# A change to a kernel

A Trainium2 kernel in raw Bass. Each change is traced through the code before it is run; then its result is given, and at the end why.

## The inputs

From the reference program:

~~~python
kernel_name = 'mk_gnn_resnorm_d4_gnn_r8_47f09b'
~~~

The reference program's inputs, by name, type and shape:

~~~text
x: float32 [6250, 128]
src: int32 [100000]
dst: int32 [100000]
edge_attr_64: float32 [100000, 64]
edge_weight: float32 [100000]
L0_gnn_w1: float32 [128, 128]
L0_gnn_b1: float32 [128]
L0_gnn_w2: float32 [128, 128]
L0_gnn_b2: float32 [128]
L1_gnn_hyperedge_weight: float32 [2500]
L1_gnn_W: float32 [128, 128]
L1_gnn_b: float32 [128]
L3_gnn_Wh_w: float32 [64, 128]
L3_gnn_Wh_b: float32 [128]
L3_gnn_Wn_w: float32 [256, 128]
L3_gnn_Wn_b: float32 [128]
L3_gnn_w_e: float32 [128, 1]
L3_gnn_ft_w: float32 [128, 128]
L3_gnn_ft_b: float32 [128]
~~~

## The kernel

This version passes the check below. Parts that the changes do not touch are left out, as marked.

~~~python
import concourse.bass as bass
from concourse import mybir
from contextlib import ExitStack, contextmanager
FP32 = mybir.dt.float32
FP16 = mybir.dt.float16
BF16 = mybir.dt.bfloat16
I32 = mybir.dt.int32
ALU = mybir.AluOpType
ACT = mybir.ActivationFunctionType
AX = mybir.AxisListType
P = 128
N, D = 6250, 128
E, DE = 100000, 64
M = 2500
NB = -(-N // P)
NP = NB * P
U = 16
HALF = U // 2
NI = -(-E // (P * U))
NT = NI * U
FULL = E // P
REST = E - FULL * P
CH = -(-NT // P)
# ... lines 24 to 27 left out
BT = -(-(FULL + 1 + NB) // U3) * U3
ROW = DE + 4
MB = -(-M // P)
MH = M - (MB - 1) * P
NH = N - (NB - 1) * P
PAD = 30000.0
LOW = -3.0e38
Q3 = 8
G = 4
RG = U // G
NG = NT // G
META = 4
# ... lines 40 to 45 stand in the diff
NM = BT // UM + NB + 1
LIST = 400
assert NT % G == 0 and BT % META == 0
assert Q3 == 2 * G and U3 // G % RG == 0
assert NI == NB
assert (P - 1) * NT + SPLIT * U == E and 0 < SPLIT < NI
assert M <= KW <= NB * P and (NB - 1) % CR == 0 and (NB - 1) % 2 == 0 and 3 * NB * NK <= BT and 2 * NM <= BT
class Names:
    pass
@contextmanager
def phase(nc, name, semaphores):
    made, S = [], {}
    for s in semaphores.split():
        base, _, n = s.partition("*")
        got = [nc.alloc_semaphore(f"{name}_{base}{k if n else ''}") for k in range(int(n or 1))]
        made += got
        S[base] = got if n else got[0]
    with nc.Block() as block:
        yield S, block
    nc.clear_and_free_semaphores(made)
    nc.all_engine_barrier()
def hold(eng, sem, value):
    eng.wait_ge(sem, value)
    eng.nop(nofuse=True)
def chain(eng, sem):
    count = [0]
    def step(ins):
        count[0] += 1
        ins.then_inc(sem, 1)
        eng.wait_ge(sem, count[0])
    return step
def window_starts(nc, engine, m, at, count, most=PARK):
    return nc.values_load_multi_w_load_instructions(m.startI[0:1, bass.ds(at, count)], engines=[engine], min_val=0, max_val=most,
                                                    skip_runtime_bounds_check_because="clamped to it")[1]
def node_view(dram, rows, width=D):
    return dram[0:rows, :].rearrange("(b p) d -> p b d", p=P)
def prepare(nc, m, a):
# ... lines 83 to 87 left out
    whole, rest = (P - 1) * NT, E - (P - 1) * NT
    with phase(nc, "prepare", "filled loaded_edges loaded_rows counted loaded_x loaded_w iota dve hw_row consts nat transposed evacuated "
# ... lines 90 to 94 left out
        def _(sp):
# ... lines 96 to 100 left out
            for t, e in ((rowI[0], a.src), (rowI[1], a.dst), (m.ew, a.ew)):
                sp.dma_start(t[0:P - 1, 0:NT], e[0:whole].rearrange("(p t) -> p t", t=NT)).then_inc(S["loaded_rows"], 16)
# ... lines 103 to 118 left out
            for i in range(BT // U):
                sp.dma_start(a.bucketed[i * U * P:(i + 1) * U * P, :].rearrange("(t p) d -> p t d", p=P),
                             m.erow[:, 0:U, :]).then_inc(S["prefilled"], 16)
            sp.wait_ge(S["scaled"], 1)
            sp.dma_start(node_view(a.table, NP), m.t[:, :, :]).then_inc(S["stored"], 16)
            sp.wait_ge(S["stored"], 16)
# ... lines 125 to 127 left out
        def _(act):
            act.dma_start(m.hwrow[:, 0:M], a.hw.rearrange("(o n) -> o n", o=1).broadcast_to([P, M])).then_inc(S["hw_row"], 16)
# ... lines 130 to 133 left out
            act.wait_ge(S["degree"], 1)
            nc.scalar.activation(m.dinv[:, :], m.deg[:, :], ACT.Sqrt).then_inc(S["root"], 1)
        @block.gpsimd
        def _(pool):
            nc.gpsimd.iota(m.iotaI[:, :], pattern=[[1, P]], base=0, channel_multiplier=0).then_inc(S["iota"], 1)
            nc.gpsimd.iota(m.pidxI[:, :], pattern=[[0, 1]], base=0, channel_multiplier=1).then_inc(S["iota"], 1)
            nc.gpsimd.iota(m.tI[:, :], pattern=[[1, BT]], base=0, channel_multiplier=0).then_inc(S["iota"], 1)
            nc.gpsimd.memset(m.erow[:, :, :], 0.0).then_inc(S["fill"], 1)
            pool.wait_ge(S["fill"], 1)
            nc.gpsimd.memset(m.erow[:, :, DE + 2:DE + 3], -1.0).then_inc(S["fill"], 1)
            nc.gpsimd.memset(m.erow[:, :, DE + 1:DE + 2], float(N)).then_inc(S["fill"], 1)
            nc.gpsimd.memset(m.agg[:, :], 0.0).then_inc(S["fill"], 1)
        @block.vector
        def _(v):
# ... lines 148 to 153 left out
            V.memset(m.ew[:, 0:NT], 0.0).then_inc(S["filled"], 1)
# ... lines 155 to 160 left out
            v.wait_ge(S["iota"], 3)
# ... lines 162 to 166 left out
            V.tensor_scalar(m.tri[:, :], m.iota[:, :], m.pidx[:, 0:1], None, ALU.is_gt).then_inc(S["consts"], 1)
# ... lines 168 to 175 left out
            V.tensor_scalar(m.tmin[:, :], m.tmin[:, :], float(PARK), None, ALU.min).then_inc(S["span_ready"], 1)
# ... lines 177 to 227 left out
                V.tensor_scalar(m.tabs[:, 0:NT], m.shi, m.iota[:, b], None, ALU.is_equal, ALU.add, accum_out=m.cnt[:, b]).then_inc(S["counted"], 1)
# ... lines 229 to 240 left out
            V.tensor_scalar(m.deg[:, :], m.ps[:, 7, 0:NB], 1.0, None, ALU.add).then_inc(S["degree"], 1)
# ... lines 242 to 247 left out
        def _(pe):
            T = nc.tensor
# ... lines 250 to 278 left out
    off, NQ = m.off, U // G
# ... lines 280 to 286 left out
            def body(t0, n):
                for q in range(NQ):
                    act.wait_ge(S["used"], n * NQ + q + 1)
                    nc.scalar.copy(m.idx[:, G * q:G * q + G], idx[:, bass.ds(t0 + G * q, G)]).then_inc(S["idx_ready"], 1)
# ... lines 291 to 293 left out
            def body(t0, n):
                for q in range(NQ):
                    hold(pool, S["idx_ready"], n * NQ + q + 1)
                    for k in range(G * q, G * q + G):
                        nc.gpsimd.indirect_dma_start(g[:, k, :], None, table,
                                                     bass.IndirectOffsetOnAxis(m.idx[:, k:k + 1], 0)).then_inc(S["landed"][k], 16)
# ... lines 300 to 302 left out
            pe.sem_inc(S["used"], NQ)
            def body(t0, n):
                for k in range(U):
                    q, e = k // G, k % G
                    if e == 0:
                        pe.wait_ge(S["onehot"], n * NQ + q + 1)
                        pe.wait_ge(S["added"], t0 + G * q + G)
                    pe.wait_ge(S["landed"][k], t0 + 16)
                    last = nc.tensor.matmul(m.ps[:, q, e * P:(e + 1) * P], g[:, k, :], m.oh[:, k, :], start=True, stop=True)
                    if e == G - 1:
                        last.then_inc(S["used"], 1)
# ... lines 314 to 326 left out
            def body(t0, n):
                start = window_starts(nc, mybir.EngineType.DVE, m, t0, U)
                for q in range(NQ):
                    v.wait_ge(S["used"], n * NQ + q + 1 + NQ)
                    onehots(t0 + U, q)
                    for e in range(G):
                        v.wait_ge(S["added"], t0 + G * q + e + U)
                        w = m.agg[:, bass.ds(start[G * q + e], WIN)]
                        V.tensor_tensor(w, w, m.ps[:, q, e * P:(e + 1) * P], ALU.add).then_inc(S["added"], 1)
# ... lines 336 to 340 left out
        for at, t in m.crow[j]:
# ... lines 342 to 348 left out
def dense_step(nc, pe, m, S, j, k, count, first=False):
# ... lines 350 to 357 left out
def hop(nc, m, a, name):
    off, NQ, NS = m.off, U // G, 2
    g = m.gather[:, 0:U * D].rearrange("p (t d) -> p t d", d=D)
    sums = [m.ps[:, NK + q, 0:P] for q in range(NS)]
    with phase(nc, name, f"landed*{U} idx_ready used onehot added round dve tables row*{CR} row_free dense") as (S, block):
# ... lines 363 to 366 left out
        def loops(eng, body, head=None):
# ... lines 368 to 379 left out
            def body(t0, n, at):
                for q in range(NQ):
                    act.wait_ge(S["used"], n * NQ + q + 1)
                    nc.scalar.copy(m.idx[:, G * q:G * q + G], m.src[:, bass.ds(t0 + G * q, G)]).then_inc(S["idx_ready"], 1)
# ... lines 384 to 386 left out
            def body(t0, n, at):
                for q in range(NQ):
                    hold(pool, S["idx_ready"], n * NQ + q + 1)
                    for k in range(G * q, G * q + G):
                        nc.gpsimd.indirect_dma_start(g[:, k, :], None, a.table,
                                                     bass.IndirectOffsetOnAxis(m.idx[:, k:k + 1], 0)).then_inc(S["landed"][k], 16)
            loops(pool, body)
        @block.tensor
        def _(pe):
            pe.sem_inc(S["used"], NQ)
            pe.sem_inc(S["row_free"], CR)
            def sparse(n, made, between):
                for k in range(U):
# ... lines 400 to 405 left out
                    if e == G - 1:
                        last.then_inc(S["used"], 1)
# ... lines 408 to 426 left out
        def _(v):
            V = nc.vector
            v.sem_inc(S["added"], NS)
# ... lines 430 to 438 left out
            def head(r, n, i0):
                gs = m.glast[:, :]
                V.tensor_scalar(gs, m.gstart[:, :], m.shift[:, 0:1], float(PARK), ALU.add, ALU.min).then_inc(S["round"], 1)
# ... lines 442 to 445 left out
                V.tensor_scalar(m.shift[:, :], m.shift[:, :], float(WIN), None, ALU.add).then_inc(S["round"], 1)
                hold(v, S["round"], r * 4 + 4)
                for q in range(NQ):
                    v.wait_ge(S["used"], n * NQ + q + 1)
                    onehots(i0 * U, q)
            def body(t0, n, at):
                start = window_starts(nc, mybir.EngineType.DVE, m, at, NQ)
                for q in range(NQ):
                    v.wait_ge(S["used"], n * NQ + q + 1 + NQ)
                    onehots(t0 + U, q)
                    v.wait_ge(S["added"], n * NQ + q + NS)
                    w = m.agg[:, bass.ds(start[q], WIN)]
                    V.tensor_tensor(w, w, sums[q % NS], ALU.add).then_inc(S["added"], 1)
# ... lines 459 to 465 left out
def hyperedges(nc, m, a):
    with phase(nc, "hyperedges", f"row*{CR} row_free dense copied") as (S, block):
# ... lines 468 to 471 left out
        def _(pe):
            pe.sem_inc(S["row_free"], CR)
# ... lines 474 to 487 left out
def members(nc, m, a):
    NQ = GM
    g = m.gather[:, 0:UM * D].rearrange("p (t d) -> p t d", d=D)
    with phase(nc, "members", f"landed*{UM} idx_ready used onehot added dve away") as (S, block):
# ... lines 492 to 497 left out
        def _(act):
            def body(n):
                lo = first_tile(act, n)
                for q in range(NQ):
                    act.wait_ge(S["used"], n * NQ + q + 1)
                    nc.scalar.copy(m.idx[:, G * q:G * q + G], m.dst[:, bass.ds(lo + G * q, G)]).then_inc(S["idx_ready"], 1)
            loop(act, body)
        @block.gpsimd
        def _(pool):
            def body(n):
                for q in range(NQ):
                    hold(pool, S["idx_ready"], n * NQ + q + 1)
                    for k in range(G * q, G * q + G):
                        nc.gpsimd.indirect_dma_start(g[:, k, :], None, a.table,
                                                     bass.IndirectOffsetOnAxis(m.idx[:, k:k + 1], 0)).then_inc(S["landed"][k], 16)
            loop(pool, body)
        @block.tensor
        def _(pe):
            pe.sem_inc(S["used"], NQ)
            def body(n):
                for k in range(UM):
                    q, e = k // G, k % G
                    if e == 0:
                        pe.wait_ge(S["onehot"], n * NQ + q + 1)
                        pe.wait_ge(S["added"], n * NQ + q + 1)
                    pe.wait_ge(S["landed"][k], n * 16 + 16)
                    last = nc.tensor.matmul(m.ps[:, q, 0:P], g[:, k, :], m.oh[:, k, :], start=e == 0, stop=e == G - 1)
                    if e == G - 1:
                        last.then_inc(S["used"], 1)
            loop(pe, body)
        @block.vector
        def _(v):
            V, step = nc.vector, chain(v, S["dve"])
            v.sem_inc(S["added"], NQ)
            step(V.tensor_copy(m.ps[:, 7, 512 - P:512], m.iota[:, :]))
            def onehots(n, first):
                lo = first_tile(v, n)
                V.tensor_scalar(m.offm[:, 0:UM], m.srcm[:, bass.ds(lo, UM)], m.winF[:, bass.ds(n, 1)], None, ALU.subtract).then_inc(S["away"], 1)
# ... lines 536 to 539 left out
            for q in range(NQ):
                v.wait_ge(S["used"], q + 1)
                make(q)
            def body(n):
                start = v.value_load(m.startI[0:1, bass.ds(n + NM, 1)], min_val=0, max_val=PARK)
                v.wait_ge(S["onehot"], n * NQ + NQ)
                make = onehots(n + 1, False)
                for q in range(NQ):
                    v.wait_ge(S["used"], n * NQ + q + 1 + NQ)
                    make(q)
                    v.wait_ge(S["added"], n * NQ + q + NQ)
                    w = m.agg[:, bass.ds(start, WIN)]
                    V.tensor_tensor(w, w, m.ps[:, q, 0:P], ALU.add).then_inc(S["added"], 1)
            loop(v, body)
def bucket_starts(nc, m):
    with phase(nc, "starts", "dve cnt_in_psum ends ends_in_psum ranked") as (S, block):
        @block.vector
        def _(v):
# ... lines 558 to 560 left out
            step(V.tensor_scalar(m.bF[:, :], m.bI[:, :], float(P - 1), None, ALU.add))
            step(V.tensor_copy(m.bI[:, :], m.bF[:, :]))
            step(V.tensor_scalar(m.bI[:, :], m.bI[:, :], 7, None, ALU.arith_shift_right))
            step(V.tensor_copy(m.bF[:, :], m.bI[:, :]))
            step(V.tensor_tensor_scan(m.ends[:, :], m.ones[:, 0:1].to_broadcast([P, NB]), m.bF[:, :], 0.0, ALU.mult, ALU.add))
            step(V.tensor_tensor(m.bF[:, :], m.ends[:, :], m.bF[:, :], ALU.subtract))
            step(V.tensor_copy(m.fac[:, :], m.bF[:, :]))
            step(V.tensor_scalar(m.bF[:, :], m.bF[:, :], float(P), -1.0, ALU.mult, ALU.add))
            step(V.tensor_tensor(m.first[:, :], m.bF[:, :], m.ps[:, 1, 0:NB], ALU.add))
            for col, u, sh in ((2, U, 4),):
                step(V.tensor_scalar(m.small[0:1, col:col + 1], m.ends[0:1, NB - 1:NB], float(u - 1), None, ALU.add))
                step(V.tensor_copy(m.smallI[0:1, col:col + 1], m.small[0:1, col:col + 1]))
                step(V.tensor_scalar(m.smallI[0:1, col:col + 1], m.smallI[0:1, col:col + 1], sh, None, ALU.arith_shift_right))
            V.tensor_copy(m.bF[:, :], m.ends[:, :]).then_inc(S["ends"], 1)
# ... lines 575 to 581 stand in the diff
                V.tensor_scalar(mask, m.shi, m.iota[:, b], None, ALU.is_equal).then_inc(S["ranked"], 1)
                v.wait_ge(S["ranked"], i * 3 + 1)
                V.tensor_tensor_scan(m.cum, m.ones[:, 0:1].to_broadcast([P, NT]), mask, m.first[:, b], ALU.mult, ALU.add).then_inc(S["ranked"], 1)
                hold(v, S["ranked"], i * 3 + 2)
                V.copy_predicated(m.rank[:, 0:NT], mask.bitcast(I32), m.cum).then_inc(S["ranked"], 1)
                v.wait_ge(S["ranked"], i * 3 + 3)
        @block.tensor
        def _(pe):
            nc.tensor.matmul(m.ps[:, 0, 0:NB], m.ones[:, :], m.cnt[:, :], start=True, stop=True).then_inc(S["cnt_in_psum"], 1)
            nc.tensor.matmul(m.ps[:, 1, 0:NB], m.tri[:, :], m.cnt[:, :], start=True, stop=True).then_inc(S["cnt_in_psum"], 1)
            pe.wait_ge(S["ends"], 1)
            nc.tensor.transpose(m.ps[0:NB, 2, 0:P], m.bF[:, :], m.ident[:, :]).then_inc(S["ends_in_psum"], 1)
            nc.tensor.transpose(m.ps[0:NB, 3, 0:P], m.fac[:, :], m.ident[:, :]).then_inc(S["ends_in_psum"], 1)
def bucket_edges(nc, m, a):
    NQ, QT = 4, U // 4
    lo = m.gather[:, 0:U * P].rearrange("p (t n) -> p t n", n=P)
    hi = m.cumhi
    with phase(nc, "bucket", f"attr*{NQ} meta*{NQ} idx_ready scattered*{U} ready used_half weighed dve started") as (S, block):
        rows = bass.AP(tensor=a.attr.tensor, offset=0, ap=[[NT * DE, P], [DE, NT], [1, DE]])
        @block.sync
        def _(sp):
            def quarter(i, q, n):
                t0 = QT * q
                sp.dma_start(m.erow[0:n, t0:t0 + QT, 0:DE], rows[0:n, bass.ds(i * U + t0, QT), :]).then_inc(S["attr"][q], 16)
            for q in range(NQ):
                quarter(0, q, P)
            for first, end, n in ((1, SPLIT, P), (SPLIT, NI, P - 1)):
                with sp.Fori(first, end) as i:
                    for q in range(NQ):
                        for k in range(QT * q, QT * q + QT):
                            hold(sp, S["scattered"][k], i * 16)
                        quarter(i, q, n)
            for k in range(U):
                sp.wait_ge(S["scattered"][k], NI * 16)
        @block.scalar
        def _(act):
            def body(i):
                for h in range(2):
                    for q in (2 * h, 2 * h + 1):
                        if not (isinstance(i, int) and i == 0):
                            for k in range(QT * q, QT * q + QT):
                                act.wait_ge(S["scattered"][k], i * 16)
                    nc.scalar.copy(m.idx[:, h * HALF:(h + 1) * HALF], m.rank[:, bass.ds(i * U + h * HALF, HALF)]).then_inc(S["idx_ready"], 1)
                    for q in (2 * h, 2 * h + 1):
                        c4, r4 = bass.ds(i * U + q * QT, QT), m.erow[:, QT * q:QT * q + QT, :]
                        nc.scalar.copy(r4[:, :, DE], m.ew[:, c4]).then_inc(S["meta"][q], 1)
                        nc.scalar.copy(r4[:, :, DE + 1], m.dst2[:, c4]).then_inc(S["meta"][q], 1)
                        nc.scalar.copy(r4[:, :, DE + 2], m.src2[:, c4]).then_inc(S["meta"][q], 1)
            body(0)
            with act.Fori(1, NI) as i:
# ... lines 632 to 646 stand in the diff
            v.sem_inc(S["used_half"], 2)
            with v.Fori(0, NI) as i:
                for h in range(2):
                    v.wait_ge(S["used_half"], i * 2 + h + 1)
                    cols = bass.ds(i * U + h * HALF, HALF)
                    hh = hi[:, h * HALF:(h + 1) * HALF, :]
                    V.tensor_tensor(hh, m.shi[:, cols].unsqueeze(2).to_broadcast([P, HALF, NB]),
                                    m.iota[:, 0:NB].unsqueeze(1).to_broadcast([P, HALF, NB]), ALU.is_equal).then_inc(S["weighed"], 1)
                    v.wait_ge(S["weighed"], i * 2 + h + 1)
                    V.tensor_tensor(hh, hh, m.himask[:, cols].unsqueeze(2).to_broadcast([P, HALF, NB]), ALU.mult).then_inc(S["ready"], 1)
                    for k in range(HALF):
                        V.tensor_scalar(lo[:, h * HALF + k, :], m.iota[:, :], m.slo[:, bass.ds(i * U + h * HALF + k, 1)],
                                        None, ALU.is_equal).then_inc(S["ready"], 1)
            v.wait_ge(S["used_half"], 2 * NI + 3)
            step(V.tensor_copy(m.chi[:, :], m.ps[:, 7, 0:NB]))
        @block.tensor
        def _(pe):
            nc.tensor.matmul(m.ps[:, 7, 0:NB], m.zerof[:, :], m.zerof[:, 0:NB], start=True, stop=False).then_inc(S["started"], 1)
            with pe.Fori(0, NI) as i:
                for h in range(2):
                    for k in range(HALF):
                        pe.wait_ge(S["ready"], i * 2 * (HALF + 1) + h * (HALF + 1) + k + 2)
                        last = nc.tensor.matmul(m.ps[:, 7, 0:NB], lo[:, h * HALF + k, :], hi[:, h * HALF + k, :],
# ... lines 670 to 676 left out
def agg_blocks(nc, m, name, blocks, ub, rhs, use, after, store, clear=True, extra=None):
    slots = m.gather[:, 0:ub * P].rearrange("p (j n) -> p j n", n=P)
    with phase(nc, name, "slot in_psum emptied dve done stored cleared") as (S, block):
        @block.scalar
        def _(act):
            with act.Fori(0, blocks // ub) as i:
# ... lines 683 to 686 left out
        def _(pe):
            pe.sem_inc(S["in_psum"], ub)
            pe.sem_inc(S["emptied"], ub)
            with pe.Fori(0, blocks // ub) as i:
                for j in range(ub):
                    pe.wait_ge(S["slot"], i * ub + j + 1)
                    pe.wait_ge(S["emptied"], i * ub + j + 1)
# ... lines 694 to 698 left out
        def _(v):
            step = chain(v, S["dve"])
            with v.Fori(0, blocks // ub) as i:
                for j in range(ub):
                    v.wait_ge(S["in_psum"], i * ub + j + 1 + ub)
                    use(v, i * ub + j, m.ps[:, j, 0:P]).then_inc(S["emptied"], 1)
            v.wait_ge(S["emptied"], blocks + ub)
            after(v, step)
            v.sem_inc(S["done"], 1)
# ... lines 708 to 712 left out
        if store:
            @block.sync
            def _(sp):
                sp.wait_ge(S["done"], 1)
                for k, (dst, src) in enumerate(store):
                    sp.dma_start(dst, src).then_inc(S["stored"], 16)
                sp.wait_ge(S["stored"], 16 * len(store))
def row_blocks(nc, m, name, rows, rhs, width, use, before, after, hidden=None):
    v3 = lambda k: m.gather[:, k * UB * P:(k + 1) * UB * P].rearrange("p (j n) -> p j n", n=P)
    row, col, hid = v3(0), v3(1), v3(2)
    with phase(nc, name, "rows_ok row turned col hid_psum hid out emptied_t emptied_h emptied dve") as (S, block):
        def free(eng, sem, i, j):
            eng.wait_ge(sem, i * UB + j + (2 if j == 0 else 1))
        @block.scalar
        def _(act):
            act.wait_ge(S["rows_ok"], 1)
            with act.Fori(0, NB // UB) as i:
                for j in range(UB):
                    act.wait_ge(S["turned"], i * UB + j + 1)
                    nc.scalar.copy(row[:, j, :], rows[:, bass.ds(i * UB + j, 1), :].rearrange("p o d -> p (o d)")).then_inc(S["row"], 1)
# ... lines 733 to 742 left out
        def _(pe):
            pe.sem_inc(S["turned"], UB)
            pe.sem_inc(S["out"], UB)
            pe.sem_inc(S["emptied"], 2)
# ... lines 747 to 765 left out
        def _(v):
            step = chain(v, S["dve"])
            before(v, step)
            v.sem_inc(S["rows_ok"], 1)
            with v.Fori(0, NB // UB) as i:
                for j in range(UB):
                    v.wait_ge(S["out"], i * UB + j + 1 + UB)
                    use(v, i * UB + j, m.ps[:, 4 + j % 2, 0:width]).then_inc(S["emptied"], 1)
            v.wait_ge(S["emptied"], NB + 2)
            after(v, step)
def layernorm(nc, m, name, store, before=None, after=None):
    sq = m.gather[:, 0:NB * D].rearrange("p (b d) -> p b d", d=D)
    halves = (slice(0, NB // 2), slice(NB // 2, NB))
    with phase(nc, name, "dve centered squared var root done stored") as (S, block):
        @block.vector
        def _(v):
# ... lines 782 to 793 left out
            v.wait_ge(S["root"], 1)
# ... lines 795 to 799 left out
            v.sem_inc(S["done"], 1)
        @block.scalar
        def _(act):
# ... lines 803 to 806 left out
            nc.scalar.activation(m.rstd[:, :], m.rstd[:, :], ACT.Sqrt).then_inc(S["root"], 1)
        if store:
            @block.sync
            def _(sp):
                sp.wait_ge(S["done"], 1)
                for dst, src in store:
                    sp.dma_start(dst, src).then_inc(S["stored"], 16)
                sp.wait_ge(S["stored"], 16 * len(store))
def bucket_lists(nc, m, a):
    PB = slice(0, NB)
# ... lines 817 to 819 left out
    first, past = m.lists[PB, 0:6], m.lists[PB, 6:12]
# ... lines 821 to 824 left out
    with phase(nc, "lists", "meta dve cmp marked counted taken listed rows") as (S, block):
        @block.sync
        def _(sp):
            for k in range(META):
                t0, n = k * (BT // META), BT // META
                sp.dma_start(m.meta[:, t0:t0 + n, :],
                             a.bucketed[t0 * P:(t0 + n) * P, DE:DE + 3].rearrange("(t p) d -> p t d", p=P)).then_inc(S["meta"], 16)
            sp.wait_ge(S["meta"], 16 * META)
        @block.vector
        def _(v):
# ... lines 835 to 846 left out
            v.wait_ge(S["meta"], 16 * META)
            for q in range(NK + 1):
                least, most = (q * KB, (q + 1) * KB) if q < NK else (0, M)
                step(V.tensor_scalar(one, dst, float(least), None, ALU.is_ge))
                V.scalar_tensor_tensor(two, dst, float(most), one, ALU.is_lt, ALU.mult).then_inc(S["taken"], 1)
# ... lines 852 to 854 left out
                step(V.tensor_reduce(first[:, q:q + 1], one[PB, :], AX.X, ALU.max))
                step(V.tensor_tensor(one[PB, :], f, fwd, ALU.mult))
                step(V.tensor_reduce(past[:, q:q + 1], one[PB, :], AX.X, ALU.max))
            step(V.tensor_scalar(first, first, -1.0, float(BT), ALU.mult, ALU.add))
            step(V.tensor_scalar(first, first, float(BT - 1), None, ALU.min))
            step(V.tensor_tensor(past, past, first, ALU.subtract))
            V.tensor_scalar(past, past, 1.0, None, ALU.max).then_inc(S["listed"], 1)
            v.wait_ge(S["rows"], 2 * NK)
# ... lines 863 to 873 left out
        def _(pe):
            T = nc.tensor
            pe.wait_ge(S["cmp"], 1)
            for k in range(2):
                T.matmul(m.ps[:, k, 0:BT // 2], m.ones[PB, :], m.tabs[PB, k * (BT // 2):(k + 1) * (BT // 2)],
                         start=True, stop=True).then_inc(S["marked"], 1)
            for q in range(NK + 1):
                pe.wait_ge(S["taken"], q + 1)
                for h in range(2):
                    T.matmul(m.ps[PB, 3 + h, 0:BT // 2], m.ones[:, PB], two[:, h * (BT // 2):(h + 1) * (BT // 2)],
                             start=True, stop=True).then_inc(S["counted"], 1)
            pe.wait_ge(S["listed"], 1)
            for q in range(NK):
                for j, t in enumerate((first, past)):
                    at = (j * NK + q) * NB
                    T.matmul(m.ps[0:1, 5, at:at + NB], t[:, q:q + 1], m.ident[PB, PB], start=True, stop=True).then_inc(S["rows"], 1)
def build_counts(nc, m, a):
    rows = [m.gather[:, e * KW:(e + 1) * KW] for e in range(2)]
    product = m.gather[:, 2 * KW:3 * KW]
    low = m.oh[:, :, :].rearrange("p t n -> p (t n)").bitcast(BF16)
    ohd = [low[:, e * KB:(e + 1) * KB] for e in range(2)]
    ohs = [low[:, 2 * KB + e * P:2 * KB + (e + 1) * P] for e in range(2)]
# ... lines 896 to 917 stand in the diff
                hold(sp, S["emptied"], b * NK + 2 * NK)
                sp.dma_start(a.counts[bass.ds(b * P, P), :], rows[e]).then_inc(S["stored"][e], 16)
            walk(sp, body)
            for e in range(2):
                sp.wait_ge(S["stored"][e], 16 * ((NB - e + 1) // 2 + 1))
# ... lines 923 to 937 stand in the diff
        def _(pe):
            T = nc.tensor
# ... lines 940 to 968 stand in the diff
                        for h in range(2):
                            v.wait_ge(S["used"], c + (h + 1))
                            V.tensor_scalar(ohs[h], m.iotab[:, :], m.meta[:, bass.ds(t + h, 1), 2], m.bF[:, bass.ds(b, 1)],
# ... lines 972 to 983 stand in the diff
            v.wait_ge(S["root"], 1)
            step(V.reciprocal(m.dv[:, :], m.dv[:, :]))
def member_lists(nc, m):
    PB = slice(0, NB)
    row = (M - 1) % P
    with phase(nc, "member_lists", "dve few before chosen rows picked turned mixed listed") as (S, block):
        @block.vector
        def _(v):
            V, step = nc.vector, chain(v, S["dve"])
            lo, n = m.lists[PB, NK:NK + 1], m.lists[PB, 6 + NK:7 + NK]
            few, st, en, col = (m.small[PB, k:k + 1] for k in (4, 5, 6, 7))
            t, t12, sel = m.tF[PB, 0:NM], m.tabs[PB, 0:NM], m.tabs[PB, NM:2 * NM]
            at = m.small[:, 3:4]
            step(V.tensor_scalar(t12, t, float(UM), None, ALU.mult))
            V.tensor_scalar(sel, t12, n, None, ALU.is_lt, ALU.add, accum_out=few).then_inc(S["few"], 1)
            step(V.tensor_scalar(at, m.pidx[:, :], float(row), None, ALU.is_equal))
            V.tensor_scalar(m.oh[:, 0, :], m.ones[:, :], at, None, ALU.mult).then_inc(S["picked"], 1)
            v.wait_ge(S["before"], 2)
# ... lines 1002 to 1006 left out
            step(V.scalar_tensor_tensor(col, st, -float(UM), lo, ALU.mult, ALU.add))
            step(V.tensor_scalar(m.oh[PB, 2, :], m.ones[PB, :], col, None, ALU.mult))
            step(V.tensor_scalar(col, m.pidx[PB, :], float(P), None, ALU.mult))
            V.tensor_scalar(m.oh[PB, 3, :], m.ones[PB, :], col, None, ALU.mult).then_inc(S["chosen"], 1)
            v.wait_ge(S["turned"], 1)
            V.tensor_copy(m.oh[:, 1, :], m.ps[:, 4, 0:P]).then_inc(S["rows"], 1)
# ... lines 1013 to 1015 left out
            step(V.tensor_scalar(r, r, float(BT), 0.0, ALU.min, ALU.max))
# ... lines 1017 to 1023 left out
            step(V.tensor_copy(m.ew[:, 0:BT], m.meta[:, 0:BT, 0]))
            step(V.tensor_copy(m.dst[:, 0:BT], m.meta[:, 0:BT, 1]))
# ... lines 1026 to 1035 left out
        def _(pe):
            T = nc.tensor
            few = m.small[PB, 4:5]
            pe.wait_ge(S["few"], 1)
            T.matmul(m.ps[PB, 0, 0:1], m.tri[PB, PB], few, start=True, stop=True).then_inc(S["before"], 1)
            T.matmul(m.ps[0:1, 1, 0:1], few, m.ones[PB, 0:1], start=True, stop=True).then_inc(S["before"], 1)
            pe.wait_ge(S["picked"], 1)
            T.matmul(m.ps[:, 4, 0:P], m.t[:, (M - 1) // P, :], m.oh[:, 0, :], start=True, stop=True).then_inc(S["turned"], 1)
            pe.wait_ge(S["rows"], 1)
            T.matmul(m.ps[:, 5, 0:P], m.oh[:, 1, :], m.WT[:, :], start=True, stop=True).then_inc(S["mixed"], 1)
            pe.wait_ge(S["chosen"], 1)
            for k in range(2):
                T.matmul(m.ps[:, 2 + k, 0:NM], m.oh[PB, 2 + k, :], m.tabs[PB, NM:2 * NM], start=True, stop=True).then_inc(S["listed"], 1)
def attend(nc, m, a):
# ... lines 1050 to 1054 left out
    attr = m.erow[:, :, :].rearrange("p t d -> p (t d)")[:, 0:U * DE].rearrange("p (t d) -> p t d", d=DE)
    with phase(nc, "attend", f"rows*{RG} landed*{J} idx_ready used now turned copied onehot hidden summed scored "
                             "max_in max_turned max_new max_spread max_set negated expd z weights added masked fell distance reset") as (S, block):
        def reached(eng, sem, value):
            if not (isinstance(value, int) and value <= 0):
                eng.wait_ge(sem, value)
# ... lines 1061 to 1066 left out
        def snap(eng, x):
            return x if isinstance(x, int) else eng.snap(x)
        @block.sync
        def _(sp):
            def body(i, slots, exists):
                n0 = snap(sp, i * J)
                for s in slots:
                    if not (isinstance(i, int) and s < RG):
                        hold(sp, S["turned"], n0 + (s - RG + 1))
                    k = s % RG * G
                    sp.dma_start(attr[:, k:k + G, :],
                                 a.bucketed[bass.ds((i * U3 + s * G) * P, G * P), 0:DE].rearrange("(t p) d -> p t d", p=P)).then_inc(S["rows"][s % RG], 16)
            run(sp, body, 0)
        @block.gpsimd
        def _(pool):
            def body(i, slots, exists):
                n0 = snap(pool, i * J)
                for s in slots:
                    hold(pool, S["idx_ready"], n0 + (s + 1))
                    if not isinstance(i, int):
                        hold(pool, S["used"], n0 + (s - J + 1))
                    for k in range(G * s, G * s + G):
                        nc.gpsimd.indirect_dma_start(g[:, k, :], None, a.table2,
                                                     bass.IndirectOffsetOnAxis(m.idx[:, k:k + 1], 0)).then_inc(S["landed"][s], 16)
            run(pool, body, 0)
        @block.scalar
        def _(act):
            A = nc.scalar
            def cast(j, tile):
                A.copy(m.idx[:, j * G:(j + 1) * G], m.dst[:, bass.ds(tile, G)]).then_inc(S["idx_ready"], 1)
            for j in range(J):
                cast(j, j * G)
            def body(i, slots, exists):
                n0, q0 = snap(act, i * J), snap(act, i * C)
                t0 = snap(act, i * U3)
                for s in slots:
                    if exists(s):
                        reached(act, S["weights"], n0 + (s - J + 1))
                        A.copy(m.now[:, s * G:(s + 1) * G], m.off[:, bass.ds(t0 + s * G, G)]).then_inc(S["now"], 1)
                        if not (isinstance(i, int) and s < J - 4):
                            act.wait_ge(S["summed"], n0 + (s + 4 - J + 1))
                            cast((s + 4) % J, t0 + (s + 4) * G)
                        h = s % 2
                        act.wait_ge(S["now"], n0 + (s + 1))
                        reached(act, S["onehot"], n0 + s)
                        for e in range(G):
                            last = A.activation(m.junk[:, e, :], m.iota[:, :], ACT.Square, scale=-1.0, bias=m.now[:, s * G + e:s * G + e + 1])
                        last.then_inc(S["distance"], 1)
                        act.wait_ge(S["distance"], n0 + (s + 1))
                        reached(act, S["turned"], n0 + (s - 2 + 1))
                        A.activation(m.ohb[:, G * h:G * h + G, :], m.junk[:, 0:G, :], ACT.Relu, scale=-1.0, bias=m.ones[:, 0:1]).then_inc(S["onehot"], 1)
                    r = s - 2
                    if exists(r):
                        h = r % 2
                        act.wait_ge(S["turned"], n0 + (r + 1))
                        reached(act, S["hidden"], n0 + (r - 2 + 1))
                        A.copy(m.eT[:, 2 * h:2 * h + 2, :], m.ps[:, h, 0:2 * P].rearrange("p (t e) -> p t e", t=2)).then_inc(S["copied"], 1)
                        A.copy(m.ohT[:, G * h:G * h + G, :], m.psb[:, h, 4 * P:8 * P].rearrange("p (t e) -> p t e", t=G)).then_inc(S["copied"], 1)
                    r = s - 5
                    if s % 2 and exists(r):
                        q = r // 2
                        act.wait_ge(S["negated"], q0 + (q + 1))
                        k = q % C
                        A.activation(m.c[:, k:k + 1], m.dif[:, 0:1], ACT.Exp).then_inc(S["expd"], 1)
                        A.activation(m.p[:, k * Q3:(k + 1) * Q3], m.sc[:, k * Q3:(k + 1) * Q3], ACT.Exp, bias=m.negm[:, 0:1],
                                     accum_out=m.zq[:, k % 2:k % 2 + 1]).then_inc(S["expd"], 1)
            run(act, body, 4)
        @block.tensor
        def _(pe):
            T = nc.tensor
            def body(i, slots, exists):
                n0, q0 = snap(pe, i * J), snap(pe, i * C)
                t0, c0, a0, r0 = snap(pe, i * U3), snap(pe, i * 2 * J), snap(pe, i * G * J), snap(pe, i * (J // RG) * 16)
                for s in slots:
# ... lines 1141 to 1153 left out
                    if s % 2 and exists(s - 3):
                        pe.wait_ge(S["max_in"], q0 + (q + 1))
                        T.transpose(m.ps[0:1, 6, 0:P], m.mx[:, 0:1], m.ident[:, :]).then_inc(S["max_turned"], 1)
# ... lines 1157 to 1167 left out
                    if s % 2 and exists(s - 3):
                        pe.wait_ge(S["max_new"], q0 + (q + 1))
                        T.matmul(m.ps[:, 7, 0:1], m.ones[0:1, :], m.mnew[0:1, 0:1], start=True, stop=True).then_inc(S["max_spread"], 1)
                    r = s - 4
                    if exists(r):
# ... lines 1173 to 1177 left out
                        last.then_inc(S["used"], 1)
            run(pe, body, 4)
        @block.vector
        def _(v):
# ... lines 1182 to 1185 left out
            def body(i, slots, exists):
                n0, q0, q2 = snap(v, i * J), snap(v, i * C), snap(v, i * 2 * C)
                t0, a0, l0 = snap(v, i * U3), snap(v, i * G * J), snap(v, i * 16 * G)
                for s in slots:
# ... lines 1190 to 1209 left out
                    if exists(r6):
                        start = window_starts(nc, mybir.EngineType.DVE, m, t0 + r6 * G, G)
                        v.wait_ge(S["used"], n0 + (r6 + 1))
                    def add(e):
                        if exists(r6):
                            reached(v, S["added"], a0 + (r6 * G + e))
                            w, ps = m.agg[:, bass.ds(start[e], WIN)], m.ps[:, 4 + r6 % 2, e * P:(e + 1) * P]
                            if r6 % 2 == 0 and e == 0:
                                k = r6 // 2 % C
                                V.scalar_tensor_tensor(w, w, m.c[:, k:k + 1], ps, ALU.mult, ALU.add).then_inc(S["added"], 1)
                            else:
                                V.tensor_tensor(w, w, ps, ALU.add).then_inc(S["added"], 1)
# ... lines 1222 to 1224 left out
                    if exists(r):
# ... lines 1226 to 1230 left out
                        V.tensor_tensor(m.hid[:, G * h:G * h + G, :], m.ps[:, 2 + h, 0:G * P].rearrange("p (t d) -> p t d", t=G),
                                        g[:, k:k + G, D:W2], ALU.add).then_inc(S["summed"], 1)
# ... lines 1233 to 1246 left out
                    if exists(r):
                        v.wait_ge(S["summed"], n0 + (r + 1))
                        for e in range(G):
                            k = r % J * G + e
                            last = V.scalar_tensor_tensor(m.hid[:, G * h + e, :], m.hid[:, G * h + e, :], 0.0, m.bias[:, 5, :], ALU.max, ALU.mult,
                                                          accum_out=m.sc[:, k:k + 1])
# ... lines 1253 to 1259 left out
                        v.wait_ge(S["masked"], q2 + (2 * q + 2))
                        V.tensor_reduce(m.mx[:, :], m.sc[:, cols], AX.X, ALU.max).then_inc(S["max_in"], 1)
            run(v, body, 6)
def gnn_kernel(nc, x, src, dst, attr, ew, w1, b1, w2, b2, hw, W, b, Wh, bh, Wn, bn, we, ft, ftb, out):
    with ExitStack() as ctx, nc.allow_non_contiguous_dma(reason="2400 hyperedge weights"):
        def sb(name, shape, dt=FP32):
            return ctx.enter_context(nc.sbuf_tensor(name, shape, dt))
        a = Names()
        a.x, a.src, a.dst, a.attr, a.ew, a.hw = x, src, dst, attr, ew, hw
        a.w1, a.b1, a.w2, a.b2, a.W, a.b = w1, b1, w2, b2, W, b
        a.Wh, a.bh, a.Wn, a.bn, a.we, a.ft, a.ftb = Wh, bh, Wn, bn, we, ft, ftb
# ... lines 1271 to 1277 stand in the diff
        m.gather = sb("gathered", [P, U3 * 2 * D])
        up = m.gather[:, U * D:]
        m.scratch = up
        m.wide = up[:, 0:NT].bitcast(I32)
        m.dhi, m.dlo, m.cum = up[:, NT:2 * NT], up[:, 2 * NT:3 * NT], up[:, 3 * NT:4 * NT]
        m.src2, m.dst2, m.himask = (up[:, 4 * CH * P + k * NT:4 * CH * P + (k + 1) * NT] for k in range(3))
        m.srcm = up[:, 0:BT + U3]
        m.cumhi = up[:, 0:U * NB].rearrange("p (t b) -> p t b", b=NB)
        low = m.gather[:, 0:U * D].bitcast(BF16)
        m.ohlo = low[:, 0:U * P].rearrange("p (t n) -> p t n", n=P)
        m.ohhi = low[:, U * P:U * P + U * NB].rearrange("p (t n) -> p t n", n=NB)
        m.erow = sb("edge_rows", [P, U, ROW])
        BX = BT + U3
        m.src, m.dst, m.ew = sb("src_t", [P, NT]), sb("dst_t", [P, BX]), sb("ew_t", [P, BT + U])
        m.off, m.start, m.rank = sb("off_t", [P, BT + U]), sb("start_t", [P, BT]), sb("rank_t", [P, NT])
        m.shi, m.slo = m.start[:, 0:NT], m.off[:, 0:NT]
        m.tabs = sb("tabs", [P, BT])
        m.tI = sb("tile_iota_i", [P, BT], I32)
        m.tF = m.tI[:, :].bitcast(FP32)
        m.startI = sb("start_i", [1, BT], I32)
        m.idx = sb("idx", [P, U3], I32)
        m.offm = sb("off_members", [P, UM])
        m.lists, m.winF = sb("lists", [P, 12]), sb("member_windows", [P, NM])
        m3 = 3 * (BT + 4)
        m.meta = m.side[:, 0:m3].rearrange("p (t d) -> p t d", d=3)
        m.hwrow = m.side[:, m3:m3 + KW]
# ... lines 1304 to 1307 left out
        m.iota, m.iotab, m.pidx = sb("iota", [P, P]), sb("iota_b", [P, P], BF16), sb("pidx", [P, 1])
        m.ident, m.identb, m.tri, m.ones = sb("ident", [P, P]), sb("ident_b", [P, P], BF16), sb("tri", [P, P]), sb("ones", [P, P])
        m.zerob, m.zerof = sb("zero_b", [P, P], BF16), sb("zero_f", [P, P])
# ... lines 1311 to 1316 left out
        m.dinv, m.deg, m.de, m.dv, m.cnt, m.first, m.ends, m.bF, m.rstd, m.fac = (
            nb(n) for n in ("dinv", "deg", "de", "dv", "cnt", "first", "ends", "bF", "rstd", "fac"))
# ... lines 1319 to 1336 left out
        m.ps = ctx.enter_context(nc.psum_tensor("ps", [P, 8, 512], FP32))
        m.psb = m.ps[:, :, :].bitcast(BF16)
        V = nc.vector
# ... lines 1340 to 1362 left out
        row_blocks(nc, m, "mlp", m.t, m.w2T[:, :], D,
                   use=lambda v, i, ps: V.tensor_tensor(blk(m.x, i), blk(m.x, i), ps, ALU.add),
                   before=lambda v, step: None,
# ... lines 1366 to 1414 left out
def store_q(nc, m, a):
    with phase(nc, "store_q", "stored") as (S, block):
        @block.sync
        def _(sp):
            sp.dma_start(node_view(a.table2[:, D:2 * D], NP), m.t[:, :, :]).then_inc(S["stored"], 16)
            sp.wait_ge(S["stored"], 16)
def softmax_factors(nc, m):
    NQ = BT // Q3
# ... lines 1423 to 1468 left out
~~~

## The check

Each version is built for the chip and then run in the instruction-level simulator with its race detector on. The run must end, and the outputs must be finite and agree with the reference within bounds. A version can fail by a data race, a semaphore race, a deadlock, NaN or inf, wrong values, a read of memory that it has not written, or a refusal by the build. The simulator fills memory that was never written with NaN and refuses most reads of bytes that still belong to an earlier tile.

## Change 1, to the kernel above

~~~diff
--- before.py
+++ after.py
@@ -40,6 +40,7 @@
 NK, KB = 5, 512
 KW = NK * KB
 SPLIT = (E - (P - 1) * NT) // U
+DUMP = BT * P
 CR = 3
 UM = 12
 GM = UM // G
@@ -575,7 +576,7 @@
             v.wait_ge(S["ends_in_psum"], 2)
             step(V.tensor_copy(m.bstart[0:NB, :], m.ps[0:NB, 3, 0:1]))
             step(V.tensor_copy(m.endp[0:NB, :], m.ps[0:NB, 2, 0:1]))
-            step(V.memset(m.rank[:, :], 0.0))
+            step(V.tensor_scalar(m.rank[:, :], m.tF[:, 0:NT], float(DUMP), None, ALU.add))
             mask = m.tabs[:, 0:NT]
             with v.Fori(0, NB) as i:
                 b = bass.ds(i, 1)
@@ -632,15 +633,14 @@
                 body(i)
         @block.gpsimd
         def _(pool):
-            for first, end, n in ((0, SPLIT, P), (SPLIT, NI, P - 1)):
-                with pool.Fori(first, end) as i:
-                    for q in range(NQ):
-                        hold(pool, S["idx_ready"], i * 2 + q // 2 + 1)
-                        hold(pool, S["attr"][q], i * 16 + 16)
-                        hold(pool, S["meta"][q], i * 3 + 3)
-                        for k in range(QT * q, QT * q + QT):
-                            nc.gpsimd.indirect_dma_start(a.bucketed, bass.IndirectOffsetOnAxis(m.idx[0:n, k:k + 1], 0),
-                                                         m.erow[0:n, k, :], None).then_inc(S["scattered"][k], 16)
+            with pool.Fori(0, NI) as i:
+                for q in range(NQ):
+                    hold(pool, S["idx_ready"], i * 2 + q // 2 + 1)
+                    hold(pool, S["attr"][q], i * 16 + 16)
+                    hold(pool, S["meta"][q], i * 3 + 3)
+                    for k in range(QT * q, QT * q + QT):
+                        nc.gpsimd.indirect_dma_start(a.bucketed, bass.IndirectOffsetOnAxis(m.idx[:, k:k + 1], 0),
+                                                     m.erow[:, k, :], None).then_inc(S["scattered"][k], 16)
         @block.vector
         def _(v):
             V, step = nc.vector, chain(v, S["dve"])
@@ -896,22 +896,17 @@
     iotaI = m.hid[:, :, :].rearrange("p t d -> p (t d)").bitcast(I32)[:, 0:KB]
     iotaK = m.junk[:, :, :].rearrange("p t d -> p (t d)").bitcast(FP16)[:, 0:KB]
     zeros = m.zerob[:, 0:1].to_broadcast([P, KB])
-    with phase(nc, "build", "iota dve ready used summed emptied stored*2 weighed degree root") as (S, block):
-        def walk(eng, body, late=None):
+    with phase(nc, "build", "iota dve ready used summed emptied stored*2 multiplied weighed degree root") as (S, block):
+        def walk(eng, body):
             body(0, 0, 0)
             with eng.Fori(0, (NB - 1) // 2) as i:
                 body(eng.snap(i * 2 + 1), 1, i)
-                if late:
-                    late(eng.snap(i * 2), 0)
                 body(eng.snap(i * 2 + 2), 0, i + 1)
-                if late:
-                    late(eng.snap(i * 2 + 1), 1)
-            if late:
-                late(NB - 1, 0)
-        def tiles(eng, b, k):
-            at = b * (3 * NK) + 3 * k
-            return [eng.value_load(m.startI[0:1, bass.ds(at + c, 1)], min_val=least, max_val=most)
-                    for c, least, most in ((0, 0, BT - 1), (1, 1, BT // 2 + 1), (2, 0, NK * (BT + NB)))]
+        def lists(eng, engine, b):
+            got = nc.values_load_multi_w_load_instructions(m.startI[0:1, bass.ds(b * (3 * NK), 3 * NK)], engines=[engine])[1]
+            return [got[3 * k:3 * k + 3] for k in range(NK)]
+        def bounded(eng, before):
+            return eng.snap(nc.s_assert_within(before, 0, NK * (BT + NB)))
         @block.sync
         def _(sp):
             def body(b, e, u):
@@ -923,15 +918,26 @@
         @block.gpsimd
         def _(pool):
             nc.gpsimd.iota(iotaI, pattern=[[1, KB]], base=0, channel_multiplier=0).then_inc(S["iota"], 1)
+            def body(b, e, u):
+                hold(pool, S["emptied"], b * NK + 2 * NK)
+                hold(pool, S["weighed"], b + 2)
+                nc.gpsimd.tensor_tensor(product, rows[e], m.hwrow[:, :], ALU.mult).then_inc(S["multiplied"], 1)
+            walk(pool, body)
         @block.scalar
         def _(act):
             def body(b, e, u):
                 act.wait_ge(S["stored"][e], u * 16 + 16)
-                act.wait_ge(S["weighed"], b + 1)
+                act.wait_ge(S["multiplied"], b + 1)
                 for k in range(NK):
                     act.wait_ge(S["summed"], b * NK + k + 1)
                     nc.scalar.copy(rows[e][:, k * KB:(k + 1) * KB], m.ps[:, k, :]).then_inc(S["emptied"], 1)
+                if not isinstance(b, int):
+                    add(b - 1)
+            def add(b):
+                act.wait_ge(S["multiplied"], b + 3)
+                nc.scalar.activation(product, product, ACT.Identity, accum_out=m.dv[:, bass.ds(b, 1)]).then_inc(S["weighed"], 1)
             walk(act, body)
+            add(NB - 1)
             act.wait_ge(S["degree"], 1)
             nc.scalar.activation(m.dv[:, :], m.dv[:, :], ACT.Sqrt).then_inc(S["root"], 1)
         @block.tensor
@@ -940,29 +946,32 @@
             pe.sem_inc(S["used"], 2)
             pe.sem_inc(S["emptied"], NK)
             def body(b, e, u):
+                at = lists(pe, mybir.EngineType.PE, b)
                 for k in range(NK):
                     pe.wait_ge(S["emptied"], b * NK + k + 1)
                     T.matmul(m.ps[:, k, :], m.zerob[:, :], zeros, start=True, stop=False)
-                    lo, n, before = tiles(pe, b, k)
+                    n, before = at[k][1], bounded(pe, at[k][2])
                     with pe.Fori(0, n) as j:
                         c = pe.snap((before + j) * 2)
                         for h in range(2):
                             pe.wait_ge(S["ready"], c + (h + 1))
                             T.matmul(m.ps[:, k, :], ohs[h], ohd[h], start=False, stop=False).then_inc(S["used"], 1)
-                    T.matmul(m.ps[:, k, :], m.zerob[:, :], zeros, start=False, stop=True).then_inc(S["summed"], 1)
+                    T.matmul(m.ps[:, k, 0:1], m.zerob[:, :], m.zerob[:, 0:1], start=False, stop=True).then_inc(S["summed"], 1)
             walk(pe, body)
         @block.vector
         def _(v):
             V, step = nc.vector, chain(v, S["dve"])
             v.sem_inc(S["weighed"], 2)
+            v.sem_inc(S["multiplied"], 2)
             v.sem_inc(S["stored"][0], 16)
             v.sem_inc(S["stored"][1], 16)
             step(V.tensor_scalar(m.bF[:, :], m.iota[:, 0:NB], -float(P), None, ALU.mult))
             v.wait_ge(S["iota"], 1)
             step(V.tensor_copy(iotaK, iotaI))
             def body(b, e, u):
+                at = lists(v, mybir.EngineType.DVE, b)
                 for k in range(NK):
-                    lo, n, before = tiles(v, b, k)
+                    lo, n, before = at[k][0], at[k][1], bounded(v, at[k][2])
                     with v.Fori(0, n) as j:
                         c = v.snap((before + j) * 2)
                         t = v.snap(nc.s_assert_within(lo + j * 2, 0, BT, skip_runtime_bounds_check_because="a list ends at the last tile"))
@@ -972,12 +981,7 @@
                                             ALU.subtract, ALU.is_equal)
                             V.tensor_scalar(ohd[h], iotaK, m.meta[:, bass.ds(t + h, 1), 1], -float(k * KB),
                                             ALU.subtract, ALU.is_equal).then_inc(S["ready"], 1)
-            def late(b, e):
-                v.wait_ge(S["emptied"], b * NK + 2 * NK)
-                v.wait_ge(S["weighed"], b + 2)
-                V.scalar_tensor_tensor(product, rows[e], 1.0, m.hwrow[:, :], ALU.mult, ALU.mult,
-                                       accum_out=m.dv[:, bass.ds(b, 1)]).then_inc(S["weighed"], 1)
-            walk(v, body, late)
+            walk(v, body)
             v.wait_ge(S["weighed"], NB + 2)
             step(V.scalar_tensor_tensor(m.dv[:, :], m.chi[:, :], m.hwrow[:, M - 1:M], m.dv[:, :], ALU.mult, ALU.add))
             V.tensor_scalar(m.dv[:, :], m.dv[:, :], 1.0, None, ALU.max).then_inc(S["degree"], 1)
@@ -1271,7 +1275,7 @@
         a.table = nc.dram_tensor("node_table", (NP, D), FP32).ap()
         a.table2 = nc.dram_tensor("node_table_xq", (NP, 2 * D), FP32).ap()
         a.counts = nc.dram_tensor("edge_counts", (NP, KW), FP32).ap()
-        a.bucketed = nc.dram_tensor("bucketed_edges", (BT * P, ROW), FP32).ap()
+        a.bucketed = nc.dram_tensor("bucketed_edges", (DUMP + NT, ROW), FP32).ap()
         m = Names()
         m.x, m.t = sb("x_nodes", [P, NB, D]), sb("t_nodes", [P, NB, D])
         m.agg, m.side = sb("agg", [P, AW]), sb("side_rows", [P, AW])
~~~

### Trace

1. The diff, hunk by hunk.
 - `DUMP = BT * P`: a new constant.
 - `bucket_starts`: `m.rank` starts as `m.tF[:, 0:NT] + DUMP` instead of 0.
 - `bucket_edges`, gpsimd: one `Fori(0, NI)` scatters all 128 partitions; it was two loops, with 127 partitions from `SPLIT` on.
 - `build_counts`, helpers: new semaphore `multiplied`; `walk` loses `late`; `tiles` becomes `lists` plus `bounded`.
 - gpsimd: a `tensor_tensor` from `rows[e]` and `m.hwrow` into `product`.
 - scalar: waits on `multiplied`; `add` sums `product` into `m.dv`.
 - tensor: 15 values per block, and a closing matmul one column wide into bank k.
 - vector: adds 2 to `multiplied`; `late` is gone.
 - DRAM: `a.bucketed` has `DUMP + NT` rows.

2. Sizes. `NI` = ceil(100000 / 2048) = 49 and `NT` = 784. Partition 127 holds 100000 - 127·784 = 432 edges, so `SPLIT` = 27. Its columns 432 to 783 are padding. `U3` is not printed, but `BT` is at least 831; for `U3` of 16, 32 or 64 it is 832, and then `DUMP` is 106496.

3. Does the new rank read something unwritten or of the wrong type? `m.tF` is the FP32 view of `m.tI`, which gpsimd fills in `prepare` with the third `iota` increment. The conversion is among omitted lines; `member_lists` uses `t = m.tF[...]` as float numbers. The phase barrier orders that write. `m.rank` and the slice are both [128, 784], and `DUMP + 783` is far below 2^24, so fp32 is exact. The instruction is inside `step`, so the next Vector instruction waits for it.

4. Where do padded entries go? `copy_predicated` overwrites rank only where `m.shi` equals a bucket number 0 to 48. The derivation of `shi` for padding is omitted. With `PAD = 30000.0` the block would be 234, matching none. Then partition 127 writes row `DUMP + t`, at most `DUMP + 783`, the last of the `DUMP + NT` rows. Rows differ for each t, so no index repeats within a DMA or between DMAs. The prefill, the metadata loads and the loads in `attend` address only the first `BT * P` rows, so dump rows are never read.

5. Does the wider scatter read unwritten bytes or race with the attribute load? From i = 27 `quarter` writes partitions 0 to 126. Partition 127 keeps the attributes of i = 26, and `prepare` zeroed all of `erow`, including its last column. The three metadata copies already cover every partition. Counts at i = 0, 27, 48: `attr` waits 16, 448, 784; `meta` 3, 84, 147; `idx_ready` for q = 3 needs 2, 56, 98. The producers give exactly these, since a 127-partition DMA also adds 16. The next load holds on `scattered`. This hunk closes.

6. `build_counts`, first trip. Vector sets `weighed` = 2 and `multiplied` = 2; PE sets `emptied` = 5. Scalar at b = 0 needs `multiplied` 1, copies five banks, and `emptied` becomes 10. Gpsimd needs `emptied` 0·5 + 10 = 10 and `weighed` 2, then makes `multiplied` 3. Scalar at b = 1 needs `multiplied` 2, copies into `rows[1]`, then `add(0)` needs 3 and makes `weighed` 3.

7. Middle trip b = 20. Scalar needs `multiplied` 21, meaning gpsimd finished b = 18, the last reader of `rows[0]` besides the store; `stored[0]` at u = 10 needs 176. After the copies `emptied` is 110, the value gpsimd holds for. Gpsimd also needs `weighed` 22, which is `add(19)` done. `add(19)` runs at the end of scalar's body(20) and needs `multiplied` 22, given by gpsimd's b = 19, which itself needs `weighed` 21 from `add(18)` in body(19). No cycle.

8. Last trip b = 48: gpsimd raises `multiplied` to 51. `add(48)` after `walk` waits for 51 and raises `weighed` to 51, which is Vector's `NB + 2`. Vector then reads `m.dv`, raises `degree`, and scalar takes the root. The removed waits of `late` are all replaced.

9. Can two engines' increments meet one wait on `multiplied` or `weighed`? Gpsimd's first `multiplied` increment follows `emptied` 10, which follows scalar copies that waited for `multiplied` 1, given only by Vector's `sem_inc`. Scalar's first `weighed` increment follows gpsimd's product, which waited for Vector's 2. Both initial additions therefore precede the other engine's increments.

10. Does `product` race? Gpsimd writes it after `weighed` reaches b + 2, so the in-place activation of b - 1 has completed. Scalar reads it after `multiplied` b + 3. The Trainium skill warns that consecutive Pool instructions are no barrier between Q7 cores; here a semaphore separates products, and each core works on its own partitions. All operands are SBUF, as gpsimd requires; the PSUM reads stay on scalar. Identity with an accumulator output computes the same sum as before, in another order of rounding.

11. The one-column closing matmul. Does shrinking it leave columns 1 to 511 unfinished? The first matmul has `start=True` over all 512 columns and the loop adds over all 512. The closer adds zero to column 0. The Trainium skill's PSUM page states that `last_mm` has no observable effect, and that MATMULs complete in program order, so `summed` on the closer covers all earlier ones. Whether the simulator keeps a per-column open group is not stated; the same page says only that hardware allows a synchronised read of a partial sum. Scalar still waits on `summed`, so no bank collision arises.

12. Loaded values. `lists` reads 15 entries at b·15; the last is 48·15 + 14 = 734, below `BT`, as asserted by `3 * NB * NK <= BT`. `window_starts` loads 16 values with the same function, so 15 is not a new extreme. No bounds are passed; `before` is bounded by `bounded`, and the tile index by its own `s_assert_within`. `n` stays unbounded, and feeds only the `Fori` end and `c`. How the builder treats an omitted bound is unknown, a residual build risk. PE and Vector read the same `n`, so `ready` and `used` still match.

13. Do `add(b - 1)` indices stay inside `m.dv`? Within the loop b runs from 1 to 48, giving 0 to 47, and `add(NB - 1)` covers 48. Each column is written once.

14. Weighing. No certain fault appears. The riskiest new access is gpsimd overwriting `product`, closed by `hold(pool, S["weighed"], b + 2)`. The remaining doubts are the unbounded register loads at build and the narrow `stop=True` matmul. The forecast is that the version passes.

Verdict before the run: it passes the check (chance of passing: 77 in 100).

### Result

The version passed the check. It also gave the right result on a Trainium2 chip.

## Why change 1 passed

A near version failed with a data race:

~~~text
RaceCondition: Single-core race (core 0)
WRITE(bucketed_edges) without proper synchronization with prior op WRITE(bucketed_edges) that updates bucket_scattered0 to 448, but this WRITE only waited on bucket_scattered0 >= 432 since its last clear or decrement (1 increments before that are not counted). Both are SDMA packets (numbered per (queue, engine) ring, over the whole run, in the order their producers registered them): prior is packet #432 on SWDGE queue 0 (qPoolDynamic) engine 15; current is packet #433 on SWDGE queue 0 (qPoolDynamic) engine 15: same ring (engine 15), but no packet from #432 up to (not including) #433 carries DM [cut]
[cut]
~~~

From that version to this one:

~~~diff
--- before.py
+++ after.py
@@ -577,6 +577,5 @@
             step(V.tensor_copy(m.bstart[0:NB, :], m.ps[0:NB, 3, 0:1]))
             step(V.tensor_copy(m.endp[0:NB, :], m.ps[0:NB, 2, 0:1]))
-            step(V.memset(m.rank[:, :], float(DUMP)))
-            step(V.tensor_scalar(m.rank[:, :], m.rank[:, :], m.pidx[:, 0:1], None, ALU.add))
+            step(V.tensor_scalar(m.rank[:, :], m.tF[:, 0:NT], float(DUMP), None, ALU.add))
             mask = m.tabs[:, 0:NT]
             with v.Fori(0, NB) as i:
@@ -1277,5 +1276,5 @@
         a.table2 = nc.dram_tensor("node_table_xq", (NP, 2 * D), FP32).ap()
         a.counts = nc.dram_tensor("edge_counts", (NP, KW), FP32).ap()
-        a.bucketed = nc.dram_tensor("bucketed_edges", (BT * P + P, ROW), FP32).ap()
+        a.bucketed = nc.dram_tensor("bucketed_edges", (DUMP + NT, ROW), FP32).ap()
         m = Names()
         m.x, m.t = sb("x_nodes", [P, NB, D]), sb("t_nodes", [P, NB, D])
~~~

Most exposed was the scatter of the padded edges. The loop now sends partition 127 in every trip, and its columns 432 to 783 are padding. Each padded entry keeps the initial rank unless `m.shi` matches a bucket; the lines that set `m.shi` for padding are left out.

`V.tensor_scalar(m.rank[:, :], m.tF[:, 0:NT], float(DUMP), None, ALU.add)` gives column t the row `DUMP + t`. Padding lies in partition 127 alone, so no two padded entries share a row, and `(DUMP + NT, ROW)` holds the last, `DUMP + 783`.

The near version added `m.pidx` instead, so every padded entry went to row `DUMP + 127`. Its message fits: `bucket_scattered0` reaches 448 = 28·16 by the scatter of k = 0 at i = 27, the first trip in which partition 127 is all padding. The later write had waited only for 432 = 27·16. It is likely the scatter of k = 1, column 433, of the same trip; the message does not print the column.

The deciding rule is in the message and in the Trainium skill's DMA page: two DMAs through one engine are not ordered, so writes to the same bytes need a semaphore wait. The loop waits for no scatter of its own trip; distinct rows make such a wait unnecessary.

The trace in hindsight. The forecast was right. Step 4 decided it: "Rows differ for each t, so no index repeats within a DMA or between DMAs." It rested on the left-out setting of `shi` and, with step 3, on the left-out conversion into `m.tF`.

Step 12 has one false phrase: `n` "feeds only the `Fori` end and `c`". On Vector it also governs `t` through `lo + j * 2`; the assertion there declares the range of `t`, with the runtime check skipped.

Step 14 ranked the `product` overwrite as riskiest, while the near version broke at the dump rows, which step 4 had closed. The pass settles, for the build and simulator, the loads without bounds and the one-column `stop=True` matmul; the chip gave the right result separately.

To carry over. When padded lanes are sent to spare rows by indirect DMA scatters that nothing orders between them, check that each padded entry has its own row across all scatters in flight, not just within one DMA, and that the DRAM tensor holds the last such row.
